# Timing of the layer-1 finish steps relative to the adjacency halves

A Trainium2 kernel in raw Bass, reviewed for correctness before it was run.

## The reference

~~~python
import numpy as np
import jax
import jax.numpy as jnp
def _softmax(x, axis=-1):
    return jax.nn.softmax(x, axis=axis)
def _gelu(x):
    return jax.nn.gelu(x, approximate=True)
def _silu(x):
    return jax.nn.silu(x)
def _sigmoid(x):
    return jax.nn.sigmoid(x)
def _layernorm(x, axis=-1, eps=1e-05):
    m = jnp.mean(x, axis=axis, keepdims=True)
    v = jnp.var(x, axis=axis, keepdims=True)
    return (x - m) / jnp.sqrt(v + eps)
def _scatter_add(tgt, idx, src, axis=0):
    return tgt.at[idx].add(src)
def _segment_sum(src, seg, n):
    return jax.ops.segment_sum(src, seg, n)
kernel_name = 'mk_adj_resnorm_d2_adj_r2_402dfb'
def setup_inputs(seed: int=0):
    np.random.seed(seed)
    _w = jnp.asarray
    def _rec_inputs():
        import jax
        import jax.numpy as jnp
        _gk = jax.random.key(seed)
        x = -0.0005207 + 1.001 * jax.random.normal(jax.random.fold_in(_gk, 1), (8192, 128), jnp.float32)
        _a = jax.random.bernoulli(jax.random.fold_in(_gk, 2), 0.000976562, (8192, 8192))
        _a = jnp.logical_or(_a, jnp.swapaxes(_a, -1, -2))
        _a = jnp.logical_or(_a, jnp.eye(8192, dtype=bool))
        _af = _a.astype(jnp.float32)
        _af = _af * jax.random.uniform(jax.random.fold_in(_gk, 3), (8192, 8192), jnp.float32, 0.05, 1)
        adj = _af
        return (x, adj)
    x, adj = _rec_inputs()
    def _L0_gnn_setup():
        import jax, jax.numpy as jnp
        import numpy as np
        N = 8192
        F_IN = 128
        F_OUT = 128
        key = jax.random.key(seed)
        k1, k2, k3, k4 = jax.random.split(key, 4)
        x = jax.random.normal(k1, (N, F_IN), dtype=jnp.float32)
        adj = jax.random.uniform(k2, (N, N), dtype=jnp.float32)
        bound = 1.0 / np.sqrt(2 * F_IN)
        W = jax.random.uniform(k3, (F_OUT, 2 * F_IN), minval=-bound, maxval=bound, dtype=jnp.float32)
        b = jax.random.uniform(k4, (F_OUT,), minval=-bound, maxval=bound, dtype=jnp.float32)
        return {'x': x, 'adj': adj, 'W': W, 'b': b}
    _L0_gnn_all = _L0_gnn_setup()
    _L0_gnn_in = {k: v for k, v in _L0_gnn_all.items() if k in ('W', 'b')}
    del _L0_gnn_all
    def _L1_gnn_setup():
        import jax, jax.numpy as jnp
        import numpy as np
        N = 4096
        IN_DIM = 128
        OUT_DIM = 128
        EDGE_P = 0.002
        key = jax.random.key(seed)
        k1, k2, k3, k4 = jax.random.split(key, 4)
        H = jax.random.normal(k1, (N, IN_DIM), dtype=jnp.float32)
        A = (jax.random.uniform(k2, (N, N)) < EDGE_P).astype(jnp.float32)
        limit = np.sqrt(6.0 / (IN_DIM + OUT_DIM)).astype(np.float32)
        W = jax.random.uniform(k3, (OUT_DIM, IN_DIM), minval=-limit, maxval=limit, dtype=jnp.float32)
        bound = 1.0 / np.sqrt(IN_DIM)
        b = jax.random.uniform(k4, (OUT_DIM,), minval=-bound, maxval=bound, dtype=jnp.float32)
        return {'H': H, 'A': A, 'W': W, 'b': b}
    _L1_gnn_all = _L1_gnn_setup()
    _L1_gnn_in = {k: v for k, v in _L1_gnn_all.items() if k in ('W', 'b')}
    del _L1_gnn_all
    return {'x': x, 'adj': adj, 'L0_gnn_W': _L0_gnn_in['W'], 'L0_gnn_b': _L0_gnn_in['b'], 'L1_gnn_W': _L1_gnn_in['W'], 'L1_gnn_b': _L1_gnn_in['b']}
def reference(x, adj, L0_gnn_W, L0_gnn_b, L1_gnn_W, L1_gnn_b):
    import jax
    import jax.numpy as jnp
    def _L0_gnn_ref(x, adj, W, b):
        import jax, jax.numpy as jnp
        import numpy as np
        N = 8192
        F_IN = 128
        F_OUT = 128
        neigh = adj @ x
        W_self = W[:, :F_IN]
        W_neigh = W[:, F_IN:]
        return x @ W_self.T + neigh @ W_neigh.T + b
    def _L1_gnn_ref(H, A, W, b):
        import jax, jax.numpy as jnp
        import numpy as np
        N = 4096
        IN_DIM = 128
        OUT_DIM = 128
        EDGE_P = 0.002
        n = A.shape[0]
        A_t = A + jnp.eye(n, dtype=A.dtype)
        D = A_t.sum(axis=1)
        D_inv = jnp.where(D > 0, D ** (-0.5), jnp.zeros_like(D))
        A_norm = D_inv[:, None] * A_t * D_inv[None, :]
        HW = H @ W.T + b
        return jax.nn.relu(A_norm @ HW)
    x = _layernorm(x + _L0_gnn_ref(x, adj, L0_gnn_W, L0_gnn_b), axis=-1)
    x = _layernorm(x + _L1_gnn_ref(x, adj, L1_gnn_W, L1_gnn_b), axis=-1)
    return x
_drawn_inputs = setup_inputs
def setup_inputs(seed=0):
    import zlib
    import numpy as np
    out = dict(_drawn_inputs(seed))
    spreads = {}
    factors = {}
    for name, (base, spread) in spreads.items():
        noise = np.random.default_rng([zlib.crc32(name.encode()), seed]).standard_normal(out[name].shape)
        drawn = base * np.exp(spread * noise) if base else spread * noise
        out[name] = jnp.asarray(drawn.astype(out[name].dtype))
    for name, factor in factors.items():
        out[name] = (out[name] * factor).astype(out[name].dtype)
    return out
~~~

## The kernel before

This version passed the check below.

~~~python
import concourse.bass as bass
from concourse import mybir
from contextlib import ExitStack, nullcontext
P = 128
F = 128
MB = 512
KC = MB // P
SB = 4
RAW = 4
HALF = KC // 2
RING = 4
EPS = 1e-5
TINY = 1.2e-38
def two_layers(nc, tiles, x_t, w0_t, w1_t, b0, b1, eye, out):
    fp32, fp32r = mybir.dt.float32, mybir.dt.float32r
    ALU, ACT = mybir.AluOpType, mybir.ActivationFunctionType
    N = x_t.shape[1]
    NB = N // MB
    NS = NB // SB
    HALVES = 2 * NB
    XLOADS = RAW
    XCOLS = N // XLOADS
    LAST = F - 1
    ROWS1 = [(0, 0, 1), (0, 1, SB), (1, 0, 1), (1, 1, SB)] + [(s, 0, SB) for s in range(2, NS)]
    FIRST = HALVES // 2
    def row_tiles(s):
        return NB + SB * s
    def base1(s):
        return sum(SB * row_tiles(t) for t in range(s))
    def late_rows(s):
        return sum(SB * t for t in range(s))
    def row_halves(s):
        order = [(None, q) for q in range(FIRST)]
        order += [(u, q) for u in range(s) for q in range(2 * SB)]
        order += [(None, q) for q in range(FIRST, HALVES)]
        return [(k, u, q) for k, (u, q) in enumerate(order)]
    def column(q):
        return (q // 2 - SB) % NB
    def releases(s, r):
        return late_rows(s) + r * s + (SB * (s - 1) + r)
    PAIRS = [(0, 1), (1, NB // 2)]
    BASE2 = base1(NS)
    USUAL = dict(add=0, turn=1, low=3, fetch=4, norm=5, scale=7, g=8, round=9, split=10)
    EARLY = dict(add=0, turn=1, fetch=2, norm=2, low=3, g=4, scale=5, round=5, split=6)
    FINISH = dict(add=1, turn=3, relu=7, residual=7, scale=9)
    def pair_halves(first):
        order = [(0, q) for q in range(2 * SB)] + [(1, q) for q in range(2 * SB)]
        if first:
            order = order[:2 * SB - 2] + order[2 * SB:2 * SB + 2] + order[2 * SB - 2:2 * SB] + order[2 * SB + 2:]
        return [(k, row, q) for k, (row, q) in enumerate(order)]
    def finish_steps(first, k, pair):
        steps = []
        for name, after in FINISH.items():
            if first:
                if k == 2 * SB + 2 + after:
                    steps.append((name, 0))
            elif k % (2 * SB) == after % (2 * SB):
                steps.append((name, pair * 2 + k // (2 * SB) - 1 - after // (2 * SB)))
        return steps[::-1]
    LEFT0 = [name for name, after in FINISH.items() if 4 * SB <= 2 * SB + 2 + after and after < 2 * SB]
    LEFT_LAST = [name for name, after in FINISH.items() if after >= 2 * SB]
    def span(eng, lo, hi):
        return nullcontext(lo) if hi - lo == 1 else eng.Fori(lo, hi)
    x1_spill = nc.dram_tensor("x1_spill", (NB, P, KC * F), fp32, kind="Internal").ap()
    low_spill = nc.dram_tensor("low_spill", (NB, P, MB), fp32, kind="Internal").ap()
    out_v = out.rearrange("(i c p) f -> i p c f", c=KC, p=P)
    ctx = ExitStack()
    with ctx:
        def sb(name, shape, dt=fp32):
            return ctx.enter_context(nc.sbuf_tensor(name, shape, dt))
        def pb(name):
            return ctx.enter_context(nc.psum_tensor(name, [P, MB], fp32))
        def sem(name):
            return ctx.enter_context(nc.semaphore(name))
        z_hi = sb("z_hi", [P, NB, KC, F], fp32r)
        z_lo = sb("z_lo", [P, NB, KC, F], fp32r)
        g_hi = sb("g_hi", [P, NB, KC, F], fp32r)
        g_lo = sb("g_lo", [P, NB, KC, F], fp32r)
        raw = sb("raw", [P, RAW, KC * MB])
        a_hi = sb("a_hi", [P, RING, HALF, MB], fp32r)
        a_lo = sb("a_lo", [P, RING, HALF, MB], fp32r)
        acc_t = sb("acc_t", [P, MB])
        feat = sb("feat", [P, KC * F])
        x1 = sb("x1", [P, KC, F])
        h = sb("h", [P, KC, F])
        wide = sb("wide", [P, KC * F])
        low = sb("low", [P, MB])
        ws_t = sb("ws_t", [P, F])
        w1_sb = sb("w1_sb", [P, F])
        ident = sb("ident", [P, P])
        ident_r = sb("ident_r", [P, P], fp32r)
        averager = sb("averager", [P, P])
        not_last = sb("not_last", [P, 1])
        b1_bc = sb("b1_bc", [P, F])
        b0_col = sb("b0_col", [P, 1])
        b0_last = sb("b0_last", [P, 1])
        stats = sb("stats", [P, KC, 6])
        mean_var = sb("mean_var", [P, KC, 2])
        deg = sb("deg", [P, KC])
        deg_pos = sb("deg_pos", [P, KC])
        pow_in = sb("pow_in", [P, 2 * KC])
        pow_out = sb("pow_out", [P, 2 * KC])
        minus_half = sb("minus_half", [P, 2 * KC])
        dinv = sb("dinv", [P, NB * KC])
        wn_t = feat[:, 0:F]
        g_raw = wide[:, :].rearrange("p (c f) -> p c f", c=KC)
        x1_back = z_hi[:, :, :, :].bitcast(fp32)
        low_back = z_lo[:, :, :, :].bitcast(fp32).rearrange("p j c f -> p j (c f)")
        relu_v = feat[:, :].rearrange("p (c f) -> p c f", c=KC)
        acc0 = pb("acc0")
        acc1 = pb("acc1")
        acc2 = pb("acc2")
        ps_tr = pb("ps_tr")
        ps_hw = pb("ps_hw")
        ps_mean = pb("ps_mean")
        ps_late = [pb(f"ps_late{n}") for n in range(2)]
        ps_z = [*ps_late, ps_tr, ps_hw]
        tr_v = ps_tr[:, :].rearrange("p (c f) -> p c f", c=KC)
        hw_v = ps_hw[:, :].rearrange("p (c f) -> p c f", c=KC)
        s_const = sem("const_loaded")
        s_b0 = sem("b0_loaded")
        s_fill = sem("constants_filled")
        s_idr = sem("ident_r_ready")
        s_wnld = sem("wn_loaded")
        s_wn = sem("wn_shifted")
        s_w = sem("weights_shifted")
        s_raw = [sem(f"raw_loaded{n}") for n in range(RAW)]
        s_zp = sem("z_in_psum")
        s_zh = sem("z_hi_ready")
        s_z = sem("z_ready")
        s_hi = sem("a_hi_ready")
        s_lo = sem("a_lo_ready")
        s_used = sem("half_used")
        s_xt = sem("x_t_loaded")
        s_row = sem("layer0_row_done")
        s_ht = sem("h_t_ready")
        s_tr = sem("h_in_psum")
        s_h = sem("h_ready")
        s_stat = sem("stats_ready")
        s_rstd = sem("rstd_ready")
        s_dinv = sem("dinv_ready")
        s_x1 = sem("x1_ready")
        s_x1st = sem("x1_stored")
        s_hw = sem("hw_in_psum")
        s_gr = sem("g_raw_ready")
        s_gh = sem("g_hi_ready")
        s_g = sem("g_ready")
        s_lowown = sem("own_low_copied")
        s_lowsum = sem("late_low_summed")
        s_lateld = sem("late_low_loaded")
        s_latest = sem("late_low_stored")
        s_lowst = sem("low_stored")
        s_back = sem("x1_and_low_back")
        s_wmean = sem("w1_mean_in_psum")
        s_oa = sem("first_half_copied")
        s_ot = sem("acc_t_ready")
        s_relu = sem("relu_ready")
        s_y = sem("y_ready")
        s_x1free = sem("x1_free")
        s_lowfree = sem("low_free")
        s_yfree = sem("y_free")
        s_yst = sem("y_stored")
        s_dve = sem("dve_step")
        s_pool = sem("pool_step")
        s_apart = sem("wait_apart")
        block = ctx.enter_context(nc.Block())
        @block.sync
        def _(sp):
            def load_x(n):
                sp.dma_start(raw[:, n, 0:XCOLS], x_t[:, n * XCOLS:(n + 1) * XCOLS]).then_inc(s_raw[n], 16)
            sp.dma_start(wn_t, w0_t[F:2 * F, :]).then_inc(s_wnld, 16)
            load_x(0)
            sp.dma_start(ws_t[:, :], w0_t[0:F, :]).then_inc(s_const, 16)
            sp.dma_start(w1_sb[:, :], w1_t).then_inc(s_const, 16)
            sp.dma_start(ident[:, :], eye).then_inc(s_const, 16)
            sp.dma_start(b1_bc[:, :], b1.to_broadcast([P, F])).then_inc(s_const, 16)
            sp.dma_start(b0_col[:, :], b0).then_inc(s_const, 16)
            sp.dma_start(b0_last[:, :], b0[LAST:F, :].to_broadcast([P, 1])).then_inc(s_const, 16)
            for n in range(1, XLOADS):
                load_x(n)
            def load(used, n, tile):
                if not (isinstance(used, int) and used == 0):
                    sp.wait_ge(s_lo, 2 * used + 2 * (n - RAW) + 2)
                sp.dma_start(raw[:, n, :], tiles[bass.ds(tile, 1), :, :].rearrange("o p n -> p (o n)")
                             ).then_inc(s_raw[n], 16)
            for n in range(RAW):
                sp.wait_ge(s_zp, (n + 1) * (NB // XLOADS))
                load(0, n, n)
            with sp.Fori(1, SB * NB // RAW) as quad:
                for n in range(RAW):
                    load(quad * RAW, n, quad * RAW + n)
            for s in range(1, NS):
                with sp.Fori(0, SB) as r:
                    used = base1(s) + r * row_tiles(s)
                    row = SB * s + r
                    for k in range(0, row_tiles(s), RAW):
                        late = k // RAW - FIRST // 2 // RAW
                        if late < 0:
                            tile = row * NB + k
                        elif late < s:
                            tile = (SB * late + r) * NB + SB * s
                        else:
                            tile = row * NB + k - RAW * s
                        for n in range(RAW):
                            load(used + k, n, tile + n)
            for k, row, q in pair_halves(True)[::2]:
                used = BASE2 + k // 2
                load(used - used % RAW, used % RAW, row * NB + q // 2)
            with sp.Fori(2, NB) as row:
                for n in range(RAW):
                    load(BASE2 + SB * row, n, row * NB + n)
        @block.scalar
        def _(act):
            act.sem_inc(s_relu, 1)
            for j in range(NB):
                act.wait_ge(s_zp, j + 1)
                nc.scalar.activation(z_hi[:, j, :, 0:LAST],
                                     ps_z[j % len(ps_z)][:, :].rearrange("p (c f) -> p c f", c=KC)[:, :, 0:LAST],
                                     ACT.Copy).then_inc(s_zh, 1)
            act.wait_ge(s_const, 6 * 16)
            nc.scalar.activation(ident_r[:, :], ident[:, :], ACT.Copy).then_inc(s_idr, 1)
            def split(done, t, hh):
                if hh == 0:
                    act.wait_ge(s_raw[t % RAW], (16 // RAW) * done + 16 * (t // RAW + 2))
                q = 2 * done + 2 * t + hh
                if not (isinstance(q, int) and q < RING):
                    act.wait_ge(s_used, q - RING + 1)
                n = (2 * t + hh) % RING
                nc.scalar.activation(a_hi[:, n, :, :],
                                     raw[:, t % RAW, hh * HALF * MB:(hh + 1) * HALF * MB]
                                     .rearrange("p (c m) -> p c m", c=HALF), ACT.Copy).then_inc(s_hi, 1)
            def copy_first(used, row):
                act.wait_ge(s_used, used)
                if not (isinstance(row, int) and row == 0):
                    act.wait_ge(s_hw, row)
                nc.scalar.activation(acc_t[:, :], acc0[:, :], ACT.Identity, bias=b0_col[:, 0:1]
                                     ).then_inc(s_oa, 1)
            def fetch_h(row):
                act.wait_ge(s_tr, row + 1)
                nc.scalar.activation(deg[:, :], tr_v[:, :, LAST], ACT.Copy)
                nc.scalar.activation(h[:, :, 0:LAST], tr_v[:, :, 0:LAST], ACT.Copy).then_inc(s_h, 1)
            def round_g(row):
                act.wait_ge(s_gr, row + 1)
                nc.scalar.activation(g_hi[:, bass.ds(row, 1), :, :].rearrange("p o c f -> p (o c) f"),
                                     g_raw, ACT.Copy).then_inc(s_gh, 1)
            def layer0_steps(when, q, used, low_before, row):
                if q == when["low"] and low_before is not None:
                    act.wait_ge(s_used, used)
                    act.wait_ge(s_lowfree, low_before)
                    nc.scalar.activation(low[:, :], acc1[:, :], ACT.Copy).then_inc(s_lowown, 1)
                if q == when["fetch"]:
                    fetch_h(row)
                if q == when["round"]:
                    round_g(row)
            for s, lo, hi in ROWS1:
                with span(act, lo, hi) as r:
                    row = SB * s + r
                    used = base1(s) + r * row_tiles(s)
                    for k, u, q in row_halves(s):
                        split(used, k // 2, k % 2)
                        if u is None and s + lo > 0:
                            layer0_steps(USUAL, q, 2 * used,
                                         releases(s, r) if SB * s + lo > SB else None, row - 1)
                        if u is None and q == FIRST + 2:
                            copy_first(2 * used + FIRST, row)
            def relu(row):
                act.wait_ge(s_tr, NB + row + 1)
                act.wait_ge(s_stat, NB + row)
                for c in range(KC):
                    last = nc.scalar.activation(relu_v[:, c, :], tr_v[:, c, :], ACT.Relu,
                                                scale=dinv[:, bass.ds(row * KC + c, 1)])
                last.then_inc(s_relu, 1)
            for lo, hi in PAIRS:
                first = lo == 0
                with span(act, lo, hi) as pair:
                    for k, _, _ in pair_halves(first):
                        split(BASE2 + pair * 2 * SB, k // 2, k % 2)
                        if first:
                            layer0_steps(EARLY, k, 2 * BASE2, releases(NS, 0), NB - 1)
                        for name, row in finish_steps(first, k, pair):
                            if name == "relu":
                                relu(row)
                    if first and "relu" in LEFT0:
                        relu(0)
            relu(NB - 1)
        @block.vector
        def _(dve):
            dve.wait_ge(s_wnld, 16)
            nc.vector.tensor_scalar(wn_t[:, 0:LAST], wn_t[:, 0:LAST], wn_t[:, LAST:F], None, ALU.subtract
                                    ).then_inc(s_wn, 1)
            nc.vector.memset(z_hi[:, :, :, LAST:F].bitcast(fp32), 1.0)
            nc.vector.memset(z_lo[:, :, :, LAST:F].bitcast(fp32), 0.0)
            nc.vector.memset(h[:, :, LAST:F], 0.0)
            nc.vector.memset(averager[:, :], 1.0 / F)
            nc.vector.memset(minus_half[:, :], -0.5).then_inc(s_fill, 1)
            for j in range(NB):
                dve.wait_ge(s_zh, j + 1)
                nc.vector.tensor_tensor(z_lo[:, j, :, 0:LAST],
                                        ps_z[j % len(ps_z)][:, :].rearrange("p (c f) -> p c f", c=KC)[:, :, 0:LAST],
                                        z_hi[:, j, :, 0:LAST].bitcast(fp32), ALU.subtract).then_inc(s_z, 1)
            dve.wait_ge(s_const, 6 * 16)
            nc.vector.tensor_scalar(ws_t[:, 0:LAST], ws_t[:, 0:LAST], ws_t[:, LAST:F], None, ALU.subtract)
            nc.vector.tensor_scalar(not_last[:, :], ident[:, LAST:P], -1.0, 1.0, ALU.mult, ALU.add)
            nc.vector.tensor_scalar(b0_col[:, :], b0_col[:, :], b0_last[:, 0:1], None, ALU.subtract
                                    ).then_inc(s_dve, 1)
            dve.wait_ge(s_dve, 1)
            nc.vector.tensor_tensor(b0_col[:, :], b0_col[:, :], ident[:, LAST:P], ALU.add)
            nc.vector.memset(ws_t[:, LAST:F], 0.0).then_inc(s_dve, 1)
            dve.wait_ge(s_dve, 2)
            nc.vector.tensor_tensor(ws_t[:, 0:LAST], ws_t[:, 0:LAST], ident[:, 0:LAST], ALU.add
                                    ).then_inc(s_dve, 1)
            dve.wait_ge(s_dve, 3)
            nc.vector.tensor_scalar(ws_t[:, 0:LAST], ws_t[:, 0:LAST], ident[:, LAST:P], None, ALU.subtract)
            dve.wait_ge(s_wmean, 1)
            nc.vector.tensor_tensor(w1_sb[:, :], w1_sb[:, :], ps_mean[:, 0:F], ALU.subtract).then_inc(s_dve, 1)
            dve.wait_ge(s_dve, 4)
            nc.vector.tensor_scalar(w1_sb[:, :], w1_sb[:, :], not_last[:, 0:1], None, ALU.mult
                                    ).then_inc(s_w, 1)
            def split(done, t, hh):
                dve.wait_ge(s_hi, 2 * done + 2 * t + hh + 1)
                n = (2 * t + hh) % RING
                nc.vector.tensor_tensor(a_lo[:, n, :, :],
                                        raw[:, t % RAW, hh * HALF * MB:(hh + 1) * HALF * MB]
                                        .rearrange("p (c m) -> p c m", c=HALF),
                                        a_hi[:, n, :, :].bitcast(fp32), ALU.subtract).then_inc(s_lo, 1)
            START = 4
            def statistics(filled, count, step):
                dve.wait_ge(filled, count)
                for c in range(KC):
                    last = nc.vector.bn_stats(stats[:, c, :], h[:, c, :])
                last.then_inc(s_dve, 1)
                dve.wait_ge(s_dve, step)
                dve.sem_inc(s_apart, 1)
                for c in range(KC):
                    last = nc.vector.bn_aggr(mean_var[:, c, :], stats[:, c, :])
                last.then_inc(s_stat, 1)
            def normalise(dst, signal, count):
                dve.wait_ge(s_rstd, count)
                for c in range(KC):
                    last = nc.vector.tensor_scalar(dst[:, c, :], h[:, c, :], mean_var[:, c, 0:1],
                                                   pow_out[:, c:c + 1], ALU.subtract, ALU.mult)
                last.then_inc(signal, 1)
            def add_second(row):
                dve.wait_ge(s_row, row + 1)
                dve.wait_ge(s_oa, row + 1)
                nc.vector.tensor_tensor(acc_t[:, :], acc2[:, :], acc_t[:, :], ALU.add).then_inc(s_ht, 1)
            def norm_out(row):
                dve.wait_ge(s_x1free, row + 1)
                normalise(x1, s_x1, row + 1)
            def make_g(row):
                dve.wait_ge(s_hw, row + 1)
                dve.wait_ge(s_rstd, row + 1)
                for c in range(KC):
                    last = nc.vector.scalar_tensor_tensor(g_raw[:, c, :], hw_v[:, c, :], pow_out[:, c:c + 1],
                                                          b1_bc[:, :], ALU.mult, ALU.add)
                last.then_inc(s_dve, 1)
                dve.wait_ge(s_dve, 2 * row + START + 2)
                dve.wait_ge(s_dinv, row + 2)
                nc.vector.tensor_tensor(g_raw, g_raw,
                                        dinv[:, bass.ds(row * KC, KC)].unsqueeze(2).to_broadcast([P, KC, F]),
                                        ALU.mult).then_inc(s_gr, 1)
            def split_g(row):
                dve.wait_ge(s_gh, row + 1)
                nc.vector.tensor_tensor(
                    g_lo[:, bass.ds(row, 1), :, :].rearrange("p o c f -> p (o c) f"), g_raw,
                    g_hi[:, bass.ds(row, 1), :, :].rearrange("p o c f -> p (o c) f").bitcast(fp32),
                    ALU.subtract).then_inc(s_g, 1)
            def layer0_steps(when, q, row):
                if q == when["add"]:
                    add_second(row)
                if q == when["norm"]:
                    statistics(s_h, row + 1, 2 * row + START + 1)
                if q == when["scale"]:
                    norm_out(row)
                if q == when["g"]:
                    make_g(row)
                if q == when["split"]:
                    split_g(row)
            def sum_late(s, r, u, end):
                late = late_rows(s) + r * s + u
                dve.wait_ge(s_used, end)
                if s == 1:
                    dve.wait_ge(s_lowfree, releases(s, r) + 1)
                    nc.vector.tensor_copy(low[:, :], ps_late[u % 2][:, :]).then_inc(s_lowsum, 1)
                else:
                    dve.wait_ge(s_lateld, 16 * (late - SB + 1))
                    nc.vector.tensor_tensor(low[:, :], ps_late[u % 2][:, :], low[:, :], ALU.add
                                            ).then_inc(s_lowsum, 1)
            for s, lo, hi in ROWS1:
                with span(dve, lo, hi) as r:
                    row = SB * s + r
                    used = base1(s) + r * row_tiles(s)
                    for k, u, q in row_halves(s):
                        split(used, k // 2, k % 2)
                        if u is None and s + lo > 0:
                            layer0_steps(USUAL, q, row - 1)
                        if u is not None and u > 0 and q == 2:
                            sum_late(s, r, u - 1, 2 * used + FIRST + 2 * SB * u)
                        if s > 0 and u is None and q == FIRST + 2:
                            sum_late(s, r, s - 1, 2 * used + FIRST + 2 * SB * s)
            START2 = START + 2 * NB
            def add_low(bank, used, row):
                dve.wait_ge(s_used, used)
                dve.wait_ge(s_tr, NB + row)
                before = low[:, :].unsqueeze(1)
                if not (isinstance(row, int) and row == NB - 1):
                    before = low_back[:, bass.ds(row, 1), :]
                nc.vector.tensor_tensor(acc_t[:, :].unsqueeze(1), bank[:, :].unsqueeze(1), before, ALU.add
                                        ).then_inc(s_ot, 1)
            def residual(row):
                dve.wait_ge(s_relu, row + 2)
                from_x1 = x1[:, :, :]
                if not (isinstance(row, int) and row == NB - 1):
                    from_x1 = x1_back[:, bass.ds(row, 1), :, :].rearrange("p o c f -> p (o c) f")
                nc.vector.tensor_tensor(h[:, :, :], relu_v, from_x1, ALU.add).then_inc(s_dve, 1)
                statistics(s_dve, 2 * row + START2 + 1, 2 * row + START2 + 2)
            def finish(row):
                dve.wait_ge(s_yfree, row + 1)
                normalise(g_raw, s_y, NB + row + 1)
            for lo, hi in PAIRS:
                first = lo == 0
                with span(dve, lo, hi) as pair:
                    base = 2 * BASE2 + pair * 4 * SB
                    for k, _, _ in pair_halves(first):
                        split(BASE2 + pair * 2 * SB, k // 2, k % 2)
                        if first:
                            layer0_steps(EARLY, k, NB - 1)
                        for name, row in finish_steps(first, k, pair):
                            if name == "add":
                                if first:
                                    dve.wait_ge(s_back, 2 * 16 * (NB - 1))
                                bank = acc0 if first or k >= 2 * SB else acc1
                                add_low(bank, base + k - FINISH["add"], row)
                            if name == "residual":
                                residual(row)
                            if name == "scale":
                                finish(row)
                    if first and "residual" in LEFT0:
                        residual(0)
                    if first and "scale" in LEFT0:
                        finish(0)
            if "scale" in LEFT_LAST:
                finish(NB - 2)
            dve.wait_ge(s_lowown, NB - SB)
            add_low(acc1, 2 * BASE2 + 2 * SB * NB, NB - 1)
            residual(NB - 1)
            finish(NB - 1)
        @block.gpsimd
        def _(pool):
            for free in (s_dinv, s_x1free, s_lowfree, s_yfree):
                pool.sem_inc(free, 1)
            pool.wait_ge(s_fill, 1)
            def row_of(t, row):
                return t[bass.ds(row, 1), :, :].rearrange("o p n -> p (o n)")
            def powers1(row):
                pool.wait_ge(s_stat, row + 1)
                pool.sem_inc(s_apart, 1)
                nc.gpsimd.tensor_scalar(pow_in[:, 0:KC], mean_var[:, :, 1], EPS, None, ALU.add)
                nc.gpsimd.tensor_scalar(deg_pos[:, :], deg[:, :], 0.0, None, ALU.is_gt)
                nc.gpsimd.tensor_scalar(pow_in[:, KC:2 * KC], deg[:, :], TINY, None, ALU.max
                                        ).then_inc(s_pool, 1)
                pool.wait_ge(s_pool, row + 1)
                nc.gpsimd.tensor_tensor(pow_out[:, :], pow_in[:, :], minus_half[:, :], ALU.pow
                                        ).then_inc(s_rstd, 1)
                pool.wait_ge(s_rstd, row + 1)
                nc.gpsimd.tensor_tensor(dinv[:, bass.ds(row * KC, KC)], pow_out[:, KC:2 * KC], deg_pos[:, :],
                                        ALU.mult).then_inc(s_dinv, 1)
            def powers2(row):
                pool.wait_ge(s_stat, NB + row + 1)
                pool.sem_inc(s_apart, 1)
                nc.gpsimd.tensor_scalar(pow_in[:, 0:KC], mean_var[:, :, 1], EPS, None, ALU.add
                                        ).then_inc(s_pool, 1)
                pool.wait_ge(s_pool, NB + row + 1)
                nc.gpsimd.tensor_tensor(pow_out[:, 0:KC], pow_in[:, 0:KC], minus_half[:, 0:KC], ALU.pow
                                        ).then_inc(s_rstd, 1)
            def landed(stored, free, n):
                pool.wait_ge(stored, 16 * (n + 1))
                pool.sem_inc(free, 1)
            def store_x1(row):
                pool.wait_ge(s_x1, row + 1)
                pool.sem_inc(s_apart, 1)
                pool.dma_start(row_of(x1_spill, row), x1[:, :, :].rearrange("p c f -> p (c f)")
                               ).then_inc(s_x1st, 16)
            def load_xt(row):
                pool.wait_ge(s_g, row)
                pool.sem_inc(s_apart, 1)
                pool.dma_start(wide[:, :], x_t[:, bass.ds(row * MB, MB)]).then_inc(s_xt, 16)
            def store_own(row):
                pool.wait_ge(s_lowown, row - SB + 1)
                pool.sem_inc(s_apart, 1)
                pool.dma_start(row_of(low_spill, row), low[:, :]).then_inc(s_lowst, 16)
                landed(s_lowst, s_lowfree, row - SB)
            def late(s, r, u):
                n = late_rows(s) + r * s + u
                if s > 1:
                    pool.dma_start(low[:, :], row_of(low_spill, SB * u + r)).then_inc(s_lateld, 16)
                pool.wait_ge(s_lowsum, n + 1)
                pool.sem_inc(s_apart, 1)
                pool.dma_start(row_of(low_spill, SB * u + r), low[:, :]).then_inc(s_latest, 16)
                landed(s_latest, s_lowfree, n)
            def bring_back(columns, used):
                for n, j in enumerate(columns):
                    if j == NB - 1:
                        continue
                    pool.wait_ge(s_used, used + 2 * n + 2)
                    pool.dma_start(x1_back[:, j, :, :].rearrange("p c f -> p (c f)"), x1_spill[j, :, :]
                                   ).then_inc(s_back, 16)
                    pool.dma_start(low_back[:, j, :], low_spill[j, :, :]).then_inc(s_back, 16)
            for s, lo, hi in ROWS1[:-1] + [(NS - 1, 0, SB - 1), (NS - 1, SB - 1, SB)]:
                with span(pool, lo, hi) as r:
                    row = SB * s + r
                    bringing = lo == SB - 1 and s == NS - 1
                    used = 2 * base1(NS - 1) + 2 * (SB - 1) * row_tiles(NS - 1)
                    if s + lo > 0:
                        powers1(row - 1)
                        store_x1(row - 1)
                    if s * SB + lo > SB:
                        store_own(row - 1)
                    if s + lo > 0:
                        landed(s_x1st, s_x1free, row - 1)
                    load_xt(row)
                    if bringing:
                        bring_back([column(q) for q in range(0, 2 * SB, 2)], used)
                    for u in range(s):
                        late(s, r, u)
                    if bringing:
                        bring_back([column(q) for q in range(2 * SB, FIRST, 2)], used + 2 * SB)
                        bring_back([column(q) for q in range(FIRST, HALVES, 2)],
                                   used + FIRST + 2 * SB * (NS - 1))
            powers1(NB - 1)
            def store_y(row):
                pool.wait_ge(s_y, row + 1)
                pool.sem_inc(s_apart, 1)
                pool.dma_start(out_v[bass.ds(row, 1), :, :, :].rearrange("o p c f -> p (o c) f"), g_raw
                               ).then_inc(s_yst, 16)
            with pool.Fori(0, NB - 1) as row:
                powers2(row)
                store_y(row)
                landed(s_yst, s_yfree, row)
            powers2(NB - 1)
            store_y(NB - 1)
            landed(s_yst, s_yfree, NB - 1)
        @block.tensor
        def _(pe):
            pe.wait_ge(s_wn, 1)
            for j in range(NB):
                n = j // (NB // XLOADS)
                if j % (NB // XLOADS) == 0:
                    pe.wait_ge(s_raw[n], 16)
                if j >= len(ps_z):
                    pe.wait_ge(s_z, j - len(ps_z) + 1)
                for c in range(KC):
                    k0 = (j * KC + c) * P - n * XCOLS
                    last = nc.tensor.matmul(ps_z[j % len(ps_z)][:, c * F:(c + 1) * F], raw[:, n, k0:k0 + P], wn_t,
                                            start=True, stop=True)
                last.then_inc(s_zp, 1)
            pe.wait_ge(s_const, 6 * 16)
            pe.wait_ge(s_fill, 1)
            nc.tensor.matmul(ps_mean[:, 0:F], averager[:, :], w1_sb[:, :], start=True, stop=True
                             ).then_inc(s_wmean, 1)
            def high(acc, n, w, first):
                for c in range(HALF):
                    for k, part in enumerate((w[1], w[0])):
                        nc.tensor.matmul(acc[:, :], part[:, c, :], a_hi[:, n, c, :],
                                         start=first and c + k == 0, stop=False)
            def low_part(acc, n, w, final):
                for c in range(HALF):
                    last = nc.tensor.matmul(acc[:, :], w[0][:, c, :], a_lo[:, n, c, :], start=False,
                                            stop=final and c == HALF - 1)
                return last
            def chunks(hi, lo, j, hh):
                return [t[:, j, hh * HALF:(hh + 1) * HALF, :] for t in (hi, lo)]
            def add_x(row):
                pe.wait_ge(s_w, 1)
                pe.wait_ge(s_xt, 16 * (row + 1))
                nc.tensor.matmul(acc2[:, :], ws_t[:, :], wide[:, :], start=False, stop=True
                                 ).then_inc(s_row, 1)
            def transpose_h(row):
                pe.wait_ge(s_ht, row + 1)
                pe.wait_ge(s_dinv, row + 1)
                for c in range(KC):
                    last = nc.tensor.transpose(ps_tr[:, c * P:(c + 1) * P], acc_t[:, c * P:(c + 1) * P],
                                               ident[:, :])
                last.then_inc(s_tr, 1)
            def project_h(row):
                for c in range(KC):
                    last = nc.tensor.matmul(ps_hw[:, c * F:(c + 1) * F], acc_t[:, c * P:(c + 1) * P],
                                            w1_sb[:, :], start=True, stop=True)
                last.then_inc(s_hw, 1)
            def layer0_steps(when, q, row):
                if q == when["turn"]:
                    transpose_h(row)
                    project_h(row)
            for s, lo, hi in ROWS1:
                with span(pe, lo, hi) as r:
                    row = SB * s + r
                    used = 2 * base1(s) + 2 * row_tiles(s) * r
                    if s + lo == 0:
                        pe.wait_ge(s_z, NB)
                    for k, u, q in row_halves(s):
                        n = k % RING
                        if u is not None:
                            bank = ps_late[u % 2]
                            g = chunks(g_hi, g_lo, SB * (s - 1) + q // 2, q % 2)
                            if u == 0 and q == 0:
                                pe.wait_ge(s_g, SB * s)
                            if q == 0 and SB * s + lo > SB:
                                pe.wait_ge(s_lowsum, late_rows(s) + r * s + max(u - 1, 0))
                            pe.wait_ge(s_hi, used + k + 1)
                            high(bank, n, g, q == 0)
                            pe.wait_ge(s_lo, used + k + 1)
                            low_part(bank, n, g, q == 2 * SB - 1).then_inc(s_used, 1)
                            continue
                        j = column(q)
                        bank = acc0 if q < FIRST else acc2
                        final = q == HALVES - 1
                        if q == 0 and s + lo > 0:
                            pe.wait_ge(s_oa, row)
                        if q == FIRST and s + lo > 0:
                            pe.wait_ge(s_ht, row)
                        z = chunks(z_hi, z_lo, j, q % 2)
                        pe.wait_ge(s_hi, used + k + 1)
                        high(bank, n, z, q % FIRST == 0)
                        pe.wait_ge(s_lo, used + k + 1)
                        last = low_part(bank, n, z, q == FIRST - 1)
                        if j < SB * s:
                            if final:
                                add_x(row)
                            g = chunks(g_hi, g_lo, j, q % 2)
                            if j == 0 and q % 2 == 0:
                                pe.wait_ge(s_g, SB * s - 1)
                                pe.wait_ge(s_lowown, row - SB)
                            if j == SB * s - 1 and q % 2 == 0:
                                pe.wait_ge(s_g, SB * s)
                            high(acc1, n, g, j == 0 and q % 2 == 0)
                            last = low_part(acc1, n, g, j == SB * s - 1 and q % 2 == 1)
                        last.then_inc(s_used, 1)
                        if final and j >= SB * s:
                            add_x(row)
                        if s + lo > 0:
                            layer0_steps(USUAL, q, row - 1)
            def transpose_ag(row):
                pe.wait_ge(s_ot, row + 1)
                pe.wait_ge(s_relu, row + 1)
                for c in range(KC):
                    ps = ps_tr[:, c * P:(c + 1) * P]
                    nc.tensor.matmul(ps, acc_t[:, c * P:(c + 1) * P], ident[:, :], start=True, stop=False)
                    for g in (g_lo, g_hi):
                        last = nc.tensor.matmul(ps, ident_r[:, :],
                                                g[:, bass.ds(row, 1), c, :].rearrange("p o f -> p (o f)"),
                                                start=False, stop=g is g_hi)
                last.then_inc(s_tr, 1)
            for lo, hi in PAIRS:
                first = lo == 0
                with span(pe, lo, hi) as pair:
                    for k, second, q in pair_halves(first):
                        row = pair * 2 + second
                        bank = acc1 if second else acc0
                        half = 2 * BASE2 + pair * 4 * SB + k
                        if q == 0 and not first:
                            pe.wait_ge(s_ot, row - 1)
                        elif q == 0 and second:
                            pe.wait_ge(s_lowown, NB - SB)
                        elif q == 0:
                            pe.wait_ge(s_oa, NB)
                        if first and not second and q == 2 * SB - 2:
                            pe.wait_ge(s_g, NB)
                        g = chunks(g_hi, g_lo, NB - SB + q // 2, q % 2)
                        pe.wait_ge(s_hi, half + 1)
                        high(bank, k % RING, g, q == 0)
                        pe.wait_ge(s_lo, half + 1)
                        low_part(bank, k % RING, g, q == 2 * SB - 1).then_inc(s_used, 1)
                        if first:
                            layer0_steps(EARLY, k, NB - 1)
                        for name, row in finish_steps(first, k, pair):
                            if name == "turn":
                                transpose_ag(row)
            transpose_ag(NB - 1)
def kernel(x, adj, L0_gnn_W, L0_gnn_b, L1_gnn_W, L1_gnn_b):
    import numpy as np
    import concourse.bacc as bacc
    from concourse.bass_utils import run_bass_kernel_spmd
    x, adj, w0, w1, b0, b1 = (np.asarray(a) for a in (x, adj, L0_gnn_W, L1_gnn_W, L0_gnn_b, L1_gnn_b))
    n, nb = x.shape[0], x.shape[0] // MB
    tiles = adj.reshape(nb, MB, nb, KC, P).transpose(0, 2, 4, 3, 1)
    tiles = np.roll(tiles, SB, axis=1)
    arrays = {
        "tiles": np.ascontiguousarray(tiles).reshape(nb * nb, P, KC * MB),
        "x_t": np.ascontiguousarray(x.T),
        "w0_t": np.ascontiguousarray(w0.T),
        "w1_t": np.ascontiguousarray(w1.T),
        "b0": np.ascontiguousarray(b0.reshape(F, 1)),
        "b1": np.ascontiguousarray(b1.reshape(1, F)),
        "eye": np.eye(P, dtype=np.float32),
    }
    nc = bacc.Bacc("TRN2", target_bir_lowering=False, num_devices=1)
    fp32 = mybir.dt.float32
    args = [nc.dram_tensor(name, a.shape, fp32, kind="ExternalInput").ap() for name, a in arrays.items()]
    out = nc.dram_tensor("out", (n, F), fp32, kind="ExternalOutput").ap()
    two_layers(nc, *args, out)
    result = run_bass_kernel_spmd(nc, [arrays], core_ids=[0])
    return result.results[0]["out"]
~~~

## The change

Layer 1 finishes each row block while the next block's adjacency halves stream through the tensor engine. The change moves the step that adds the finished PSUM bank to the stored partial sum one half earlier. `acc_t` is then ready sooner for the transposing matmuls, and the bank is released sooner. The other finish steps keep their places, and the waited-for count follows from the same table.

~~~diff
--- before.py
+++ after.py
@@ -41,9 +41,9 @@
     PAIRS = [(0, 1), (1, NB // 2)]
     BASE2 = base1(NS)
     USUAL = dict(add=0, turn=1, low=3, fetch=4, norm=5, scale=7, g=8, round=9, split=10)
     EARLY = dict(add=0, turn=1, fetch=2, norm=2, low=3, g=4, scale=5, round=5, split=6)
-    FINISH = dict(add=1, turn=3, relu=7, residual=7, scale=9)
+    FINISH = dict(add=0, turn=3, relu=7, residual=7, scale=9)
     def pair_halves(first):
         order = [(0, q) for q in range(2 * SB)] + [(1, q) for q in range(2 * SB)]
         if first:
             order = order[:2 * SB - 2] + order[2 * SB:2 * SB + 2] + order[2 * SB - 2:2 * SB] + order[2 * SB + 2:]
~~~

## The check

The check is the build for the chip, then a run in the instruction-level simulator with its race detector on. The run must end, and the outputs must be finite and agree with the reference within bounds. The ways it can end:

A. it passes
B. a data race: two accesses to the same memory (SBUF, PSUM or DRAM) that nothing orders, a PSUM bank conflict among them
C. a semaphore race: a wait that different increments can meet, or an increment or clear that is not ordered with a wait and can change what the wait sees
D. deadlock or hang: instructions wait on each other for ever, whether the build finds the cycle, the simulator stops, or the run times out
E. NaN or inf turns up in an output or on the way
F. wrong values: finite, but they differ from the reference by more than the check allows
G. a read of memory that was never written or still holds another tile's data, or an access out of bounds
H. the build refuses the kernel: no space, an operand or instruction that the hardware rules do not allow, or a check of the builder such as low-precision accumulation
I. the chip stops the program with an error

## The review, before the run

Constants: NB=16, SB=4, NS=4, RING=4. A steady pair has 16 halves, k=0..15. Even rows use `acc0` and odd rows use `acc1`. Only `FINISH["add"]` moves, so the checks are which trips it fires on, what it waits for, and which orderings leaned on its old place.

**Coverage of rows.** In the first pair `k == 2 * SB + 2 + after` gives k=10, row 0. In pairs 1..7, `k % 8 == 0` gives k=0 for row 2p-1 and k=8 for row 2p, so rows 1..14. Row 15 is added after the loop. Each row is added once, and `s_ot` still reaches 16. `LEFT0` stays relu and residual, and `LEFT_LAST` stays scale.

**Completion count.** `add_low(bank, base + k - FINISH["add"], row)` gives base+0, base+8, and base+10 in the first pair. These are the values used before. In the first pair, row 0's last halves are k=8 and 9, so base+10 is exact. The bank choice `first or k >= 2 * SB` picks `acc1` at k=0 and `acc0` at k=8 and k=10, which is right.

**PSUM reuse.** The vector engine reads `acc1` at k=0 while PE fills `acc0`. PE reopens `acc1` at k=8 only after `pe.wait_ge(s_ot, row - 1)` with row=2p+1, so s_ot ≥ 2p, meaning add(2p-1) is done. `acc0` at the next k=0 needs s_ot ≥ 2p+1, meaning add(2p) is done. The banks never collide.

**acc_t.** The add waits `s_tr >= NB + row`, so transpose_ag(row-1) has finished reading. For row 0 that count only covers transpose_h(15), and project_h(15) also reads `acc_t`. However, make_g(15) has already waited `s_hw`, and s_used ≥ base+10 lies past project_h in PE order.

**Reversed order of add and scale.** This place deserves the least trust. Both steps used to fall on k%8=1, and `steps[::-1]` put scale(r-1) before add(r). The chain s_ot, s_tr, s_relu therefore also told residual(r) that scale(r-1) had finished reading `h`. Now add(r) runs at k=0 and scale(r-1) at k=1, so that chain no longer covers it.

Another chain does. residual(r) at k=7 follows split(7), which waits `s_hi` for half 7. ACT raised that only after `s_used` for half 3. PE raised that after `s_lo` for half 3, which comes from split(3), behind scale at k=1 in the vector queue. The same holds eight halves later. So the write of `h` stays ordered after the read.

`mean_var` is rewritten only after the `s_dve` increment of residual(r), which is later still. `pow_out` is rewritten by Pool only after bn_aggr(r) raises `s_stat`, again behind scale(r-1).

**Deadlock.** At k=0 the vector engine has issued split(0) and waits for half base-1, which needs of the vector engine only work that stands earlier in its queue. Its `s_tr` wait needs transpose_ag(2p-2), issued by PE at k=11 of the previous pair. At k=8 it needs transpose_ag(2p-1), issued at PE k=3. That needs add(2p-1) at k=0 and relu(2p-2) at ACT k=15 of the previous pair.

That relu needs the statistics of row 2p-3 at k=7 of the previous pair and no later vector work. In the first pair, k=10 needs half 9. PE's `s_g >= 16` wait at k=8 is met by split_g at k=6. No cycle appears. scale(r-1) still gets `s_yfree` and `s_rstd` from Pool, and neither depends on add(r).

**Loads back.** `s_back >= 2*16*15 = 480` is still waited before the first read of `low_back`. Pool issues all 30 transfers before powers1(15), which make_g(15) at k=4 already depends on.

**Counts elsewhere.** `s_dve` values 2*row+START2+1 and +2 come from residual and statistics, whose order is unchanged. `s_y`, `s_yfree` and `s_stat` keep one producer each and the same totals.

**Numerics, shapes, space.** The operands, dtypes and arithmetic are the same, and there are no new buffers or instructions. `g_raw` writes remain behind `s_yfree`.

Chances: A 93%, B 3%, C 0.5%, D 2%, E 0.3%, F 0.7%, G 0.2%, H 0.2%, I 0.1%.

Forecast: A.

## The result

The version passed the check.

## An earlier try

An earlier version of this change deadlocked:

~~~text
DeadlockException: Deadlock detected!
simulate(): machine quiescent with 9 timeline(s) still parked — deadlock:
  core 0 I-2408: parked on SemWait { wait: SyncWait { sync_type: semaphore, id: 120, ant_name: Some("h_in_psum"), wait_mode: sem_ge_imm, wait_value: Some(32), wait_reg: None }, receive_overhead_ns: 4 }
  core 0 I-3915: parked on SemWait { wait: SyncWait { sync_type: semaphore, id: 123, ant_name: Some("rstd_ready"), wait_mode: sem_ge_imm, wait_value: Some(31), wait_reg: None }, receive_overhead_ns: 7 }
  core 0 I-3916: parked on DeviceAcquire { device: Engine { engine: DVE, component: WAIT_STAGE }, role: OTHER, parts: DeviceParts { mask: 65535, mode: 0 } }
  core 0 I-3917: parked on DeviceAcquire { device: Engine { engine: DVE, component: WAIT_STAGE }, role: OTHER, parts: DeviceParts { mask: 65535, mode: 0 } }
  core 0 I-3918: parked on DeviceAcquire { device: Engine { engine: DVE, component: WAIT_STAGE }, role: OTHER, parts: DeviceParts { mask: 65535, mode: 0 } }
  core 0 I-3921: parked on DeviceAcquire { device: Engine { engine: DVE, component: WAIT_STAGE }, role: OTHER, parts: DeviceParts { mask: 65535, mode: 0 } }
[cut]
~~~

From that version to this one:

~~~diff
--- before.py
+++ after.py
@@ -42,7 +42,7 @@
     BASE2 = base1(NS)
     USUAL = dict(add=0, turn=1, low=3, fetch=4, norm=5, scale=7, g=8, round=9, split=10)
     EARLY = dict(add=0, turn=1, fetch=2, norm=2, low=3, g=4, scale=5, round=5, split=6)
-    FINISH = dict(add=2, turn=4, relu=8, residual=9, scale=11)
+    FINISH = dict(add=0, turn=3, relu=7, residual=7, scale=9)
     def pair_halves(first):
         order = [(0, q) for q in range(2 * SB)] + [(1, q) for q in range(2 * SB)]
         if first:
~~~

## Why

The passing run and one earlier deadlock are shown. The orderings below are read from the code.

**Every row needs each step once.** In the steady pairs, `finish_steps` names row `pair * 2 + k // (2 * SB) - 1 - after // (2 * SB)`. With `add=0` the step fires at k=0 and k=8 and covers rows 1 to 14. Row 0 fires at k=10 of the first pair and row 15 after the loop, so `s_ot` reaches 16. `relu=7` and `residual=7` reach row 14 at k=15 of pair 7. `scale=9` reaches only row 13 there, and the tail supplies the rest with `if "scale" in LEFT_LAST: finish(NB - 2)`.

**The earlier try shows how this breaks.** Its table had `relu=8, residual=9, scale=11`, and the rest of the code was the same. An offset of 8 or more adds one row of lag, so in pair 7 relu fires at k=8 for row 13 and residual at k=9 for row 13. The tail repairs only scale, so relu(14) and residual(14) were never emitted.

On the vector engine, `finish(NB - 2)` stands before `add_low(acc1, 2 * BASE2 + 2 * SB * NB, NB - 1)`. The former waits for `s_rstd` = 16+14+1 = 31, which is the printed `rstd_ready` wait. Pool's powers2(14) would give it, but waits for `s_stat` 31, which the missing residual(14) was meant to raise; residual(15), the next step that raises `s_stat`, stands behind this wait. The add of row 15 is held behind that wait, so `s_ot` stays at 15.

On PE, transpose_ag(15) therefore never passes `pe.wait_ge(s_ot, row + 1)`. Its `s_relu` wait for 16 would fail too, since 1+14 = 15. On ACT, relu(15) waits for `s_tr` 32, the printed `h_in_psum` wait. The Pool and PE waits are derived, because the printed list is cut.

**The bank is complete when read.** `add_low(bank, base + k - FINISH["add"], row)` cancels the shift and waits for base+0, base+8 and base+10 as before. Row 0's last halves are k=8 and k=9. A fixed `k - 1` in that line would ask for one half too few (not run).

**The right bank is read.** `bank = acc0 if first or k >= 2 * SB else acc1` picks `acc0` at k=8. The add now sits exactly on that edge. With `>` the old k=9 would still work, but k=8 would read `acc1` (not run).

**The bank is not refilled too early.** `pe.wait_ge(s_ot, row - 1)` holds `acc1` at k=8 until add(2p-1) is done, and `acc0` at the next k=0 until add(2p) is done.

**`acc_t` is free.** `dve.wait_ge(s_tr, NB + row)` follows the transposes of the previous row. For row 0, project_h(15) also read `acc_t`. `make_g` has already waited on `s_hw` for that row at k=4, before the add at k=10.

**`h` survives until it is read.** Add(r) at k=0 now precedes scale(r-1) at k=1, while residual(r) writes `h` at k=7. Scale stands before split(3) in the vector queue. PE waits on `s_lo` for half 3 before transpose_ag(r), ACT's relu(r) waits on `s_tr`, and residual(r) waits on `s_relu`. The ring gives a second path through `s_used` and `s_hi`.

**Not settled.** No run leaves out a single wait, so which of the two paths the race detector used for `h` is not shown. The earlier try changed all five offsets, so it says nothing about add alone. No timing is shown.

## On a chip

The Trainium skill's PSUM page says the hardware does not arbitrate two engines on one bank and quadrant but raises an error, so the `s_used` and `s_ot` ordering of `acc0` and `acc1` must hold on the chip as well. By the code that order rests on semaphores, not on timing. No chip run is shown, nor whether the earlier add saves time.

## The review in hindsight

The forecast was right. The deciding steps were the row count, "k=0 for row 2p-1 and k=8 for row 2p, so rows 1..14", the observation that the waited counts stay base+0, base+8 and base+10, and "`LEFT0` stays relu and residual, and `LEFT_LAST` stays scale". The earlier deadlock broke at that last point: its table put relu and residual into `LEFT_LAST`, where the tail emits only scale.

There are one omission and two small slips. The review says of the chain s_ot, s_tr, s_relu that "that chain no longer covers it", which is right for the chain it names, but it does not mention one that ends in the same `s_relu` wait. The link starting at add(r) is indeed lost, but PE's `s_lo` wait for half 3 comes before transpose_ag(r) at k=3, so the same `s_relu` wait still orders the write of `h`. The review's second chain is valid, so the conclusion stands.

The deadlock paragraph gives k=11 and k=15 of the previous pair for transpose_ag(2p-2) and relu(2p-2). For pair 1 those are k=13 and the `LEFT0` tail after the loop, since the first pair uses `2 * SB + 2 + after`. The dependencies there are also met. The same paragraph says that this relu needs "no later vector work" than the statistics at k=7, but through `s_tr` it also needs later vector work such as add(2p-2) at k=8 of the previous pair (k=10 for pair 1). That work stands earlier in the vector queue than the add that waits, so no cycle follows.

## What to carry to other kernels

When a table of offsets places pipelined steps, recount for every step which rows the prologue, the loop and the tail emit, above all when an offset crosses a whole period. The earlier try lost relu and residual of one row that way, and the printed waits stood on later steps, so trace each wait back to a producer that may be missing. When two steps on one engine swap order, find the chain that now orders the buffer the later one used to protect.
